# A change to a kernel

A Trainium2 kernel in Tile for eight cores. Each change is traced through the code before it is run; then its result is given, and at the end why.

## The inputs

From the reference program:

~~~python
kernel_name = 'mk_conv_preact_d1_conv_nchw64_01a86f'
~~~

The reference program's inputs, by name, type and shape, before any split over the cores:

~~~text
x: bfloat16 [2048, 64, 16, 16]
L0_conv_w_up: bfloat16 [64, 64, 4, 4]
L0_conv_b_up: bfloat16 [64]
L0_conv_w_left: bfloat16 [64, 64, 4, 4]
L0_conv_b_left: bfloat16 [64]
L0_conv_w_right: bfloat16 [64, 64, 4, 4]
L0_conv_b_right: bfloat16 [64]
~~~

## The kernel

This version passes the check below.

~~~python
import numpy as np
import concourse.bass as bass
from concourse import mybir
from concourse.libnrt import PhysicalAddress, logical_to_physical_core_id, get_dma_mask_from_physical
F32 = mybir.dt.float32
BF16 = mybir.dt.bfloat16
ACT = mybir.ActivationFunctionType
OP = mybir.AluOpType
ET = mybir.EngineType
N_ARMS = 128
ROUNDS = [2, 3, 3, 4, 5, 6, 6] + [8] * 14
OWN = 8
SMALL = 7
SLOTS = 4
STREAMS = 3
PF = 5
XBUFS = 7
WARM = {1: 3, 2: 8, 3: 5, 4: 5, 5: 5}
EARLY = (1, 2, 3, 4, 5)
ACT_STATS = 2
PER = sum(ROUNDS)
PER0 = sum(ROUNDS[:OWN])
assert 7 * PER + PER0 == 1024
TAPS = {
    "up": [(0, 0), (0, 1), (1, 1), (2, 1), (2, 2)],
    "left": [(1, 1), (2, 0), (2, 1), (2, 2), (3, 1)],
    "right": [(1, 1), (2, 1), (2, 2), (2, 3), (3, 3)],
}
CONVS = ["up", "left", "right"]
ORG = {"up": (0, 0), "left": (1, 0), "right": (1, 1)}
def out_mask():
    m = np.ones((16, 16), np.uint8)
    for i in range(9):
        m[i, 7 + i : 16] = 0
    for i in range(7):
        m[9 + i, 0 : i + 1] = 0
    m[0, 4:7] = 0
    m[1, 6:8] = 0
    for i, j in [(2, 8), (3, 9), (6, 12), (7, 13), (8, 14), (9, 14), (10, 14), (11, 15)]:
        m[i, j] = 0
    m[13:, 14:] = 0
    m[15, 13] = 0
    m[15, 7:9] = 0
    for i, j in [(13, 5), (14, 6), (8, 0), (9, 1), (7, 0), (3, 0)]:
        m[i, j] = 0
    m[0:3, 0:2] = 0
    m[0, 2] = 0
    return m
WRAPS = [
    (108, 120, [(13, -11, 2), (37, 37, 4)]),
    (139, 127, [(74, 74, 2)]),
    (23, 239, [(234, -198, 2), (20, 20, 4)]),
    (21, 249, [(247, -209, 2), (17, 17, 4)]),
    (82, 298, [(176, -256, 2)]),
    (73, 301, [(194, -262, 2)]),
]
def input_shard_spec():
    return {}
def view(ap, off, dims):
    return bass.AP(ap.tensor, ap.offset + off, [ap.ap[0], *dims])
class Arm:
    def __init__(self, arm):
        self.rank = arm.logical % 8
        base = arm.logical - self.rank
        phys = [logical_to_physical_core_id(base + q, arm.node_id_4) for q in range(8)]
        masks = [get_dma_mask_from_physical(phys[q], phys[0]) for q in range(8)]
        root = PhysicalAddress.from_phys(phys[0], node_id=arm.node_id_4)
        self.to_root = dict(pid=root.pnc, routing_id=root.rid, dma_engine_mask=masks[self.rank])
        self.incs = [bin(m).count("1") for m in masks]
def kernel(tc, ins, outs):
    nc = tc.nc
    x, out = ins["x"], outs[0]
    xv = x[:, :, :, :].rearrange("(j b) c h w -> (b c) j (h w)", b=2)
    ov = out[:, :, :, :].rearrange("(j b) c h w -> (b c) j (h w)", b=2)
    import ml_dtypes
    eye = nc.inline_tensor(np.eye(128, dtype=ml_dtypes.bfloat16), name="eye")
    mask = np.stack([out_mask()[ORG[n][0] :: 2, ORG[n][1] :: 2].flatten() for n in CONVS])
    mask = nc.inline_tensor(np.broadcast_to(mask[None], (128, 3, 64)).copy(), name="mask")
    R = len(ROUNDS)
    offs = [sum(ROUNDS[:k]) for k in range(R)]
    owns = [p if k < OWN else 0 for k, p in enumerate(ROUNDS)]
    def at(r, k, n=1):
        o = 7 * offs[k] + sum(owns[:k]) + (owns[k] + (r - 1) * ROUNDS[k] if r else 0)
        return slice(o, o + n * ROUNDS[k])
    with (
        tc.sbuf_pool(name="const", bufs=1) as cp,
        tc.sbuf_pool(name="xp", bufs=1) as xp,
        tc.sbuf_pool(name="recv", bufs=SLOTS) as rp,
        tc.sbuf_pool(name="small", bufs=4) as sp,
        tc.psum_pool(name="ps", bufs=2) as pp,
        tc.psum_pool(name="pst", bufs=1) as pt,
    ):
        scratch = rp.tile([128, 7 * 2048], BF16, name="recv")
        wsb = scratch[0:64, : 3 * 2048].rearrange("o (v f) -> o v f", v=3)
        bsb = cp.tile([128, 3, 2, 64], BF16, name="bsb")
        eyesb = cp.tile([128, 128], BF16, name="eyesb")
        msb = cp.tile([128, 3, 64], mybir.dt.uint8, name="msb")
        wl = cp.tile([128, 3, 5, 128], BF16, name="wl")
        ones = cp.tile([128, 512], BF16, name="ones")
        zeros = cp.tile([128, 512], BF16, name="zeros")
        warm = cp.tile([1, 1], F32, name="warm")
        eps = cp.tile([128, 1], F32, name="eps")
        ys = [cp.tile([128, 8, 18, 18], BF16, name=f"y{i}") for i in range(3)]
        xbuf = [xp.tile([128, 8, 256], BF16, name=f"xt{i}") for i in range(XBUFS)]
        xts = [cp.tile([128, P, 256], BF16, name=f"xs{k}") for k, P in enumerate(ROUNDS[:SMALL])]
        xts += [xbuf[i % XBUFS] for i in range(R - SMALL)]
        def load_w(eng, v):
            wd = ins["L0_conv_w_" + CONVS[v]][:, :, :, :].rearrange("o c h w -> o (c h w)")
            eng.dma_start(
                out=wsb[:, v].rearrange("o (b f) -> o b f", b=2),
                in_=bass.AP(wd.tensor, wd.offset, [wd.ap[0], [0, 2], wd.ap[1]]),
            )
        with tc.manual_schedule(engines={ET.SP}):
            for arm in tc.SwitchCoreId([ET.SP], n=N_ARMS):
                nc.sync.dma_start(out=xts[0][:], in_=xv[:, at(arm.logical % 8, 0)])
            nc.sync.dma_start(out=eyesb[:], in_=eye[:])
            load_w(nc.sync, 1)
            load_w(nc.sync, 0)
            for arm in tc.SwitchCoreId([ET.SP], n=N_ARMS):
                nc.sync.dma_start(out=xts[1][:], in_=xv[:, at(arm.logical % 8, 1)])
            load_w(nc.sync, 2)
            for arm in tc.SwitchCoreId([ET.SP], n=N_ARMS):
                r = arm.logical % 8
                for k in range(2, PF if r else OWN - 1):
                    nc.sync.dma_start(out=xts[k][:], in_=xv[:, at(r, k)])
        nc.gpsimd.dma_start(out=msb[:], in_=mask[:])
        nc.gpsimd.memset(bsb[:], 0.0)
        for v, n in enumerate(CONVS):
            bd = ins["L0_conv_b_" + n][:]
            nc.gpsimd.dma_start(out=bsb[0:1, v], in_=bass.AP(bd.tensor, bd.offset, [[0, 1], [0, 2], bd.ap[0]]))
        for y, j in [(ys[1], 0), (ys[2], 0), (ys[0], 2)]:
            nc.gpsimd.memset(view(y[:], j * 324, [[324, 8 - j], [17 * 18, 2], [1, 18]]), 0.0)
            nc.gpsimd.memset(view(y[:], j * 324, [[324, 8 - j], [18, 18], [17, 2]]), 0.0)
        def prepare():
            nc.vector.memset(zeros[:], 0.0)
            nc.vector.memset(ones[:], 1.0)
            nc.vector.memset(warm[:], 1.0)
            nc.vector.memset(eps[:], 1e-5)
            nc.scalar.activation(out=warm[:], in_=warm[:], func=ACT.Sqrt)
            nc.vector.memset(view(ys[0][:], 0, [[324, 2], [17 * 18, 2], [1, 18]]), 0.0)
            nc.vector.memset(wl[0:64, :, :, 64:128], 0.0)
            nc.vector.memset(view(ys[0][:], 0, [[324, 2], [18, 18], [17, 2]]), 0.0)
            nc.vector.memset(wl[64:128, :, :, 0:64], 0.0)
        def warmup(n):
            for _ in range(n):
                nc.tensor.matmul(heat[:], zeros[:, :128], zeros[:], start=True, stop=True)
        def weights(v):
            wps = pp.tile([128, 5, 64], BF16, name="wps", tag=f"cv{v}")
            for t, (a, b) in enumerate(TAPS[CONVS[v]]):
                src = view(wsb, v * 2048 + a * 4 + b, [[16, 128]])
                nc.tensor.transpose(wps[:, t], src, eyesb[0:64, 0:64])
            for p in (0, 64):
                half = (slice(p, p + 64), v, slice(None), slice(p, p + 64))
                if v < 2:
                    nc.scalar.copy(wl[half], wps[p : p + 64])
                else:
                    nc.vector.tensor_copy(wl[half], wps[p : p + 64])
        def stats(k):
            P, xt = ROUNDS[k], xts[k]
            if k == ACT_STATS:
                hs = sp.tile([128, 8, 2], F32, name="hs")
                junk = cp.tile([128, 256], BF16, name="junk")
                return hs, [
                    lambda j=j, i=i, func=func, scale=scale: nc.scalar.activation(
                        out=junk[:], in_=xt[:, j], func=func, scale=scale, accum_out=hs[:, j, i : i + 1]
                    )
                    for j in range(P)
                    for i, (func, scale) in enumerate([(ACT.Identity, 1 / 512), (ACT.Square, 512**-0.5)])
                ]
            st = sp.tile([128, 8, 2, 6], F32, name="st")
            return st, [lambda j=j: nc.vector.bn_stats(out=st[:, j, 0], in_=xt[:, j]) for j in range(P)]
        def moments(k, st):
            P = ROUNDS[k]
            mv = sp.tile([128, 8, 2], F32, name="mv")
            sd = sp.tile([128, 8], F32, name="sd")
            rstd = sp.tile([128, 8], F32, name="rstd")
            nmr = sp.tile([128, 8], F32, name="nmr")
            mean, var = mv[:, :P, 0], mv[:, :P, 1]
            sd, rstd, nmr = sd[:, :P], rstd[:, :P], nmr[:, :P]
            stt = nc.vector.scalar_tensor_tensor
            swap = [i ^ 1 for i in range(32)]
            if k == ACT_STATS:
                other = sp.tile([128, 8, 2], F32, name="other")
                before = [
                    lambda: nc.vector.stream_shuffle(out=other[:, :P], in_=st[:, :P], mask=swap),
                    lambda: nc.vector.tensor_tensor(out=mv[:, :P], in0=st[:, :P], in1=other[:, :P], op=OP.add),
                    lambda: stt(out=sd, in0=mean, scalar=-1.0, in1=mean, op0=OP.mult, op1=OP.mult),
                    lambda: nc.vector.tensor_tensor(out=sd, in0=var, in1=sd, op=OP.add),
                    lambda: nc.vector.tensor_scalar_max(out=var, in0=sd, scalar1=0.0),
                ]
            else:
                before = [
                    lambda: nc.vector.stream_shuffle(out=st[:, :P, 1], in_=st[:, :P, 0], mask=swap),
                    *(lambda j=j: nc.vector.bn_aggr(out=mv[:, j], in_=st[:, j]) for j in range(P)),
                ]
            sqrt = lambda: nc.scalar.activation(out=sd, in_=var, func=ACT.Sqrt, bias=eps[:])
            after = [
                lambda: nc.vector.reciprocal(rstd, sd),
                lambda: stt(out=nmr, in0=mean, scalar=-1.0, in1=rstd, op0=OP.mult, op1=OP.mult),
            ]
            return (rstd, nmr), before, sqrt, after
        def weave(one, two):
            for i in range(max(len(one), len(two))):
                for steps in (one, two):
                    if i < len(steps):
                        steps[i]()
        def normalize(k, rstd, nmr):
            P, xt, y = ROUNDS[k], xts[k], ys[k % 3]
            def one(j):
                y_j = y[:, j, 1:17, 1:17]
                x_j = xt[:, j].rearrange("p (h w) -> p h w", h=16)
                a, b = rstd[:, j : j + 1], nmr[:, j : j + 1]
                if k == 0:
                    nc.vector.tensor_scalar(out=y_j, in0=x_j, scalar1=a, scalar2=b, op0=OP.mult, op1=OP.add)
                else:
                    nc.scalar.activation(out=y_j, in_=x_j, func=ACT.Identity, bias=b, scale=a)
            return [lambda j=j: one(j) for j in range(P)]
        def wraps(k):
            P, y = ROUNDS[k], ys[k % 3]
            for i, (d, s, dims) in enumerate(WRAPS):
                copy = nc.vector.tensor_copy if k < 2 and i % 2 else nc.scalar.copy
                copy(
                    view(y[:], d, [[324, P], *([a, n] for a, _, n in dims)]),
                    view(y[:], s, [[324, P], *([b, n] for _, b, n in dims)]),
                )
        def convs(k):
            P, xt, y = ROUNDS[k], xts[k], ys[k % 3]
            pss = []
            for v, n in enumerate(CONVS):
                ps = pp.tile([128, 8, 8, 8], F32, name="cps", tag=f"cv{v}")
                pss.append(ps)
                r0, c0 = ORG[n]
                xo = view(xt[:], r0 * 16 + c0, [[256, P], [32, 8], [2, 8]])
                nc.tensor.matmul(ps[:, :P], eyesb[:], xo, start=True, stop=False)
                nc.tensor.matmul(
                    ps[:, :P], bsb[:, v].rearrange("a b o -> a (b o)"), ones[:, : P * 64], start=False, stop=False
                )
            for v, (n, ps) in enumerate(zip(CONVS, pss)):
                for t, (a, b) in enumerate(TAPS[n]):
                    rhs = view(y[:], a * 18 + b, [[324, P], [36, 8], [2, 8]])
                    nc.tensor.matmul(ps[:, :P], wl[:, v, t], rhs, start=False, stop=t == 4)
            return pss
        def adds(k, pss):
            P, xt = ROUNDS[k], xts[k]
            steps = []
            for v, n in enumerate(CONVS):
                r0, c0 = ORG[n]
                xo = view(xt[:], r0 * 16 + c0, [[256, P], [32, 8], [2, 8]])
                m = view(msb[:], v * 64, [[0, P], [8, 8], [1, 8]])
                steps.append(lambda xo=xo, m=m, ps=pss[v]: nc.vector.copy_predicated(xo, m, ps[:, :P]))
            return steps
        def exchange(k):
            P, xt, f = ROUNDS[k], xts[k], k + PF
            recv = rp.tile([128, 7 * 2048], BF16, name="recv")
            with tc.collective(
                replica_groups=[list(range(8))],
                shared_outs=[recv[:]],
                sems=2,
                alternate_barrier_sems=True,
                stream=f"s{k % STREAMS}",
            ) as cc:
                for arm in tc.SwitchCoreId([ET.Pool, ET.SP], n=N_ARMS):
                    me = Arm(arm)
                    r = me.rank
                    if r:
                        send = cc.remote_dma(
                            recv[:, (r - 1) * P * 256 : r * P * 256],
                            xt[:, :P].rearrange("p j f -> p (j f)"),
                            remote_sem=cc.sems[r // 4],
                            **me.to_root,
                        )
                        if f < R:
                            with tc.issue_after(send.ins):
                                nc.gpsimd.dma_start(out=xts[f][:, : ROUNDS[f]], in_=xv[:, at(r, f)])
                    else:
                        if OWN <= f < SMALL + XBUFS:
                            nc.gpsimd.memset(xts[f][:], 0.0)
                        cc.wait_entry_barrier(synchronizes=[recv[:]])
                        if k < OWN:
                            nc.sync.dma_start(out=ov[:, at(0, k)], in_=xt[:, :P])
                        if k == 0:
                            nc.sync.dma_start(out=xts[OWN - 1][:], in_=xv[:, at(0, OWN - 1)])
                        for sem, q, n in [(cc.sems[0], 1, 3), (cc.sems[1], 4, 4)]:
                            src = recv[:, (q - 1) * P * 256 : (q - 1 + n) * P * 256]
                            cc.wait_inc(sem, sum(me.incs[q : q + n]), acquire=[src])
                            nc.sync.dma_start(
                                out=ov[:, at(q, k, n)], in_=src.rearrange("p (j f) -> p j f", f=256)
                            )
        heat = pt.tile([128, 512], F32, name="heat")
        with tc.manual_schedule(engines={ET.PE, ET.DVE, ET.Activation}):
            prepare()
            warmup(8)
            st = {k: stats(k) for k in range(R)}
            mo = {}
            def bn(k):
                return st[k][1] if k < R else []
            def before(k):
                mo[k] = moments(k, st[k][0])
                return mo[k][1]
            weave(bn(0), [])
            weave(before(0), [])
            mo[0][2]()
            weights(1)
            weave(mo[0][3], [])
            warmup(1)
            weights(0)
            weave(normalize(0, *mo[0][0]), [])
            wraps(0)
            warmup(2)
            weights(2)
            warmup(2)
            weave(bn(1), [])
            add = adds(0, convs(0))
            weave(before(1), add)
            weave(bn(2)[:-1], [])
            mo[1][2]()
            weave(bn(2)[-1:], [])
            weave(mo[1][3], [])
            warmup(10)
            exchange(0)
            add = []
            for k in range(R):
                norm = normalize(k + 1, *mo[k + 1][0]) if k + 1 < R else []
                if k + 2 < R:
                    next_bn = bn(k + 3)
                    steps = before(k + 2)
                    _, _, sqrt, after = mo[k + 2]
                    if k == 0:
                        weave(steps, next_bn[:2])
                        weave(norm, [])
                        wraps(k + 1)
                        sqrt()
                        weave(next_bn[2:], [])
                        weave(after, [])
                    elif k in EARLY:
                        weave(steps, add)
                        weave(norm, [])
                        wraps(k + 1)
                        sqrt()
                        weave(next_bn[:1], [])
                        weave(after, next_bn[1:])
                    else:
                        n = len(next_bn) // 2
                        weave(steps, next_bn[:n])
                        weave(norm[:3], [])
                        sqrt()
                        weave(norm[3:], [])
                        wraps(k + 1)
                        weave(next_bn[n : n + 1], [])
                        weave(after, [])
                        weave(add, next_bn[n + 1 :])
                else:
                    weave(norm, [])
                    if norm:
                        wraps(k + 1)
                    weave(add, [])
                if k:
                    exchange(k)
                if k + 1 < R:
                    add = adds(k + 1, convs(k + 1))
                warmup(WARM.get(k + 1, 0))
~~~

## The check

Each version is built for the chip and then run in the instruction-level simulator with its race detector on. The run must end, and the outputs must be finite and agree with the reference within bounds. A version can fail by a data race, a semaphore race, a deadlock, NaN or inf, wrong values, a read of memory that it has not written, or a refusal by the build. The simulator fills memory that was never written with NaN and refuses most reads of bytes that still belong to an earlier tile. Tile gives a tile its slot at its first write; tiles of one tag take their slots in the order in which the code first writes them, while other ready work may be reordered; a deadlock over slots is found when the kernel is built.

## Change 1, to the kernel above

~~~diff
--- before.py
+++ after.py
@@ -17,7 +17,6 @@
 XBUFS = 7
 WARM = {1: 3, 2: 8, 3: 5, 4: 5, 5: 5}
 EARLY = (1, 2, 3, 4, 5)
-ACT_STATS = 2
 PER = sum(ROUNDS)
 PER0 = sum(ROUNDS[:OWN])
 assert 7 * PER + PER0 == 1024
@@ -27,6 +26,7 @@
     "right": [(1, 1), (2, 1), (2, 2), (2, 3), (3, 3)],
 }
 CONVS = ["up", "left", "right"]
+ORDER = (1, 0, 2)
 ORG = {"up": (0, 0), "left": (1, 0), "right": (1, 1)}
 def out_mask():
     m = np.ones((16, 16), np.uint8)
@@ -116,13 +116,10 @@
             nc.sync.dma_start(out=eyesb[:], in_=eye[:])
             load_w(nc.sync, 1)
             load_w(nc.sync, 0)
-            for arm in tc.SwitchCoreId([ET.SP], n=N_ARMS):
-                nc.sync.dma_start(out=xts[1][:], in_=xv[:, at(arm.logical % 8, 1)])
             load_w(nc.sync, 2)
             for arm in tc.SwitchCoreId([ET.SP], n=N_ARMS):
-                r = arm.logical % 8
-                for k in range(2, PF if r else OWN - 1):
-                    nc.sync.dma_start(out=xts[k][:], in_=xv[:, at(r, k)])
+                for k in range(1, PF):
+                    nc.sync.dma_start(out=xts[k][:], in_=xv[:, at(arm.logical % 8, k)])
         nc.gpsimd.dma_start(out=msb[:], in_=mask[:])
         nc.gpsimd.memset(bsb[:], 0.0)
         for v, n in enumerate(CONVS):
@@ -151,22 +148,12 @@
                 nc.tensor.transpose(wps[:, t], src, eyesb[0:64, 0:64])
             for p in (0, 64):
                 half = (slice(p, p + 64), v, slice(None), slice(p, p + 64))
-                if v < 2:
+                if v:
                     nc.scalar.copy(wl[half], wps[p : p + 64])
                 else:
                     nc.vector.tensor_copy(wl[half], wps[p : p + 64])
         def stats(k):
             P, xt = ROUNDS[k], xts[k]
-            if k == ACT_STATS:
-                hs = sp.tile([128, 8, 2], F32, name="hs")
-                junk = cp.tile([128, 256], BF16, name="junk")
-                return hs, [
-                    lambda j=j, i=i, func=func, scale=scale: nc.scalar.activation(
-                        out=junk[:], in_=xt[:, j], func=func, scale=scale, accum_out=hs[:, j, i : i + 1]
-                    )
-                    for j in range(P)
-                    for i, (func, scale) in enumerate([(ACT.Identity, 1 / 512), (ACT.Square, 512**-0.5)])
-                ]
             st = sp.tile([128, 8, 2, 6], F32, name="st")
             return st, [lambda j=j: nc.vector.bn_stats(out=st[:, j, 0], in_=xt[:, j]) for j in range(P)]
         def moments(k, st):
@@ -179,20 +166,10 @@
             sd, rstd, nmr = sd[:, :P], rstd[:, :P], nmr[:, :P]
             stt = nc.vector.scalar_tensor_tensor
             swap = [i ^ 1 for i in range(32)]
-            if k == ACT_STATS:
-                other = sp.tile([128, 8, 2], F32, name="other")
-                before = [
-                    lambda: nc.vector.stream_shuffle(out=other[:, :P], in_=st[:, :P], mask=swap),
-                    lambda: nc.vector.tensor_tensor(out=mv[:, :P], in0=st[:, :P], in1=other[:, :P], op=OP.add),
-                    lambda: stt(out=sd, in0=mean, scalar=-1.0, in1=mean, op0=OP.mult, op1=OP.mult),
-                    lambda: nc.vector.tensor_tensor(out=sd, in0=var, in1=sd, op=OP.add),
-                    lambda: nc.vector.tensor_scalar_max(out=var, in0=sd, scalar1=0.0),
-                ]
-            else:
-                before = [
-                    lambda: nc.vector.stream_shuffle(out=st[:, :P, 1], in_=st[:, :P, 0], mask=swap),
-                    *(lambda j=j: nc.vector.bn_aggr(out=mv[:, j], in_=st[:, j]) for j in range(P)),
-                ]
+            before = [
+                lambda: nc.vector.stream_shuffle(out=st[:, :P, 1], in_=st[:, :P, 0], mask=swap),
+                *(lambda j=j: nc.vector.bn_aggr(out=mv[:, j], in_=st[:, j]) for j in range(P)),
+            ]
             sqrt = lambda: nc.scalar.activation(out=sd, in_=var, func=ACT.Sqrt, bias=eps[:])
             after = [
                 lambda: nc.vector.reciprocal(rstd, sd),
@@ -210,7 +187,7 @@
                 y_j = y[:, j, 1:17, 1:17]
                 x_j = xt[:, j].rearrange("p (h w) -> p h w", h=16)
                 a, b = rstd[:, j : j + 1], nmr[:, j : j + 1]
-                if k == 0:
+                if k == 0 or (k, j) == (1, 0):
                     nc.vector.tensor_scalar(out=y_j, in0=x_j, scalar1=a, scalar2=b, op0=OP.mult, op1=OP.add)
                 else:
                     nc.scalar.activation(out=y_j, in_=x_j, func=ACT.Identity, bias=b, scale=a)
@@ -223,8 +200,8 @@
                     view(y[:], d, [[324, P], *([a, n] for a, _, n in dims)]),
                     view(y[:], s, [[324, P], *([b, n] for _, b, n in dims)]),
                 )
-        def convs(k):
-            P, xt, y = ROUNDS[k], xts[k], ys[k % 3]
+        def starts(k):
+            P, xt = ROUNDS[k], xts[k]
             pss = []
             for v, n in enumerate(CONVS):
                 ps = pp.tile([128, 8, 8, 8], F32, name="cps", tag=f"cv{v}")
@@ -235,16 +212,18 @@
                 nc.tensor.matmul(
                     ps[:, :P], bsb[:, v].rearrange("a b o -> a (b o)"), ones[:, : P * 64], start=False, stop=False
                 )
-            for v, (n, ps) in enumerate(zip(CONVS, pss)):
-                for t, (a, b) in enumerate(TAPS[n]):
+            return pss
+        def taps(k, pss):
+            P, y = ROUNDS[k], ys[k % 3]
+            for v in ORDER:
+                for t, (a, b) in enumerate(TAPS[CONVS[v]]):
                     rhs = view(y[:], a * 18 + b, [[324, P], [36, 8], [2, 8]])
-                    nc.tensor.matmul(ps[:, :P], wl[:, v, t], rhs, start=False, stop=t == 4)
-            return pss
+                    nc.tensor.matmul(pss[v][:, :P], wl[:, v, t], rhs, start=False, stop=t == 4)
         def adds(k, pss):
             P, xt = ROUNDS[k], xts[k]
             steps = []
-            for v, n in enumerate(CONVS):
-                r0, c0 = ORG[n]
+            for v in ORDER:
+                r0, c0 = ORG[CONVS[v]]
                 xo = view(xt[:], r0 * 16 + c0, [[256, P], [32, 8], [2, 8]])
                 m = view(msb[:], v * 64, [[0, P], [8, 8], [1, 8]])
                 steps.append(lambda xo=xo, m=m, ps=pss[v]: nc.vector.copy_predicated(xo, m, ps[:, :P]))
@@ -279,7 +258,8 @@
                         if k < OWN:
                             nc.sync.dma_start(out=ov[:, at(0, k)], in_=xt[:, :P])
                         if k == 0:
-                            nc.sync.dma_start(out=xts[OWN - 1][:], in_=xv[:, at(0, OWN - 1)])
+                            for g in range(PF, OWN):
+                                nc.sync.dma_start(out=xts[g][:], in_=xv[:, at(0, g)])
                         for sem, q, n in [(cc.sems[0], 1, 3), (cc.sems[1], 4, 4)]:
                             src = recv[:, (q - 1) * P * 256 : (q - 1 + n) * P * 256]
                             cc.wait_inc(sem, sum(me.incs[q : q + n]), acquire=[src])
@@ -306,16 +286,16 @@
             weights(0)
             weave(normalize(0, *mo[0][0]), [])
             wraps(0)
+            pss = starts(0)
             warmup(2)
             weights(2)
-            warmup(2)
+            taps(0, pss)
             weave(bn(1), [])
-            add = adds(0, convs(0))
-            weave(before(1), add)
-            weave(bn(2)[:-1], [])
+            weave(before(1), adds(0, pss))
             mo[1][2]()
-            weave(bn(2)[-1:], [])
+            weave(bn(2)[:1], [])
             weave(mo[1][3], [])
+            pss = starts(1)
             warmup(10)
             exchange(0)
             add = []
@@ -326,12 +306,13 @@
                     steps = before(k + 2)
                     _, _, sqrt, after = mo[k + 2]
                     if k == 0:
-                        weave(steps, next_bn[:2])
                         weave(norm, [])
+                        weave(bn(2)[1:], [])
+                        weave(steps, next_bn[:1])
                         wraps(k + 1)
                         sqrt()
-                        weave(next_bn[2:], [])
-                        weave(after, [])
+                        weave(next_bn[1:3], [])
+                        weave(after, next_bn[3:])
                     elif k in EARLY:
                         weave(steps, add)
                         weave(norm, [])
@@ -357,5 +338,8 @@
                 if k:
                     exchange(k)
                 if k + 1 < R:
-                    add = adds(k + 1, convs(k + 1))
+                    if k:
+                        pss = starts(k + 1)
+                    taps(k + 1, pss)
+                    add = adds(k + 1, pss)
                 warmup(WARM.get(k + 1, 0))
~~~

### Trace

1. Hunks in order.
 - `ACT_STATS` is deleted; `ORDER = (1, 0, 2)` is added.
 - SP preload: `xts[1]` moves after `load_w(nc.sync, 2)`; every rank loads k = 1..4. Rank 0 formerly loaded up to 6 there.
 - `weights`: v = 0 copies on DVE, v = 1, 2 on ACT (`if v:`).
 - `stats`/`moments`: the ACT path for k = 2, with `hs`, `junk` and `other`, is removed.
 - `normalize`: (1, 0) goes to DVE.
 - `convs` splits into `starts` (tags cv0..cv2, residual and bias matmuls) and `taps`; `adds` follows `ORDER`.
 - `exchange(0)`, rank 0: loads `xts[5]`, `[6]`, `[7]` rather than only `[7]`.
 - Prologue: `starts(0)` precedes `weights(2)`; `starts(1)` precedes `exchange(0)`; `bn(2)` splits 1 + 2.
 - Loop k = 0: `norm` first, `bn(3)` split 1, 2, 1; `starts(k + 1)` only if k.

2. Leftover names. `ACT_STATS` was read in `stats` and `moments`; both branches are gone. No `convs(` call remains: the prologue and the loop tail call `starts` and `taps`. In `adds`, `ps=pss[v]` is bound as a lambda default, so rebinding the outer `pss` cannot change it. Closed.

3. Who writes each `xts[k]` before its first read? For r ≠ 0: 0 by the first switch, 1..4 by `for k in range(1, PF)`, 5 and on by `f = k + PF` from `exchange(0)`. For rank 0: 0, then 1..4, then `for g in range(PF, OWN)` gives 5, 6, 7; k = 8..13 come from the Pool memset `OWN <= f < SMALL + XBUFS` (exchanges 3..8); k = 14..20 reuse `xbuf`. No index is dropped.
 Shapes: `xts[5]` and `[6]` are [128, 6, 256], and `at(0, 5)` has length `ROUNDS[5]` = 6, likewise 6. `xts[7]` is `xbuf[0]` with 8, and `at(0, 7)` has 8. All match.

4. Is `xts[5]` late on rank 0? Its first reader is `bn(5)`, issued as `next_bn` at k = 2. The load is in `exchange(0)`, traced before the loop, so the write precedes the read and Tile attaches the wait. On rank 0 SP stores `ov` for k = 0 (needs `adds(0)`), then issues three loads, all ahead of both `cc.wait_inc` calls in the printed text. Could that feed a cycle? Loads need `adds(0)`, through the store ahead of them; `adds(0)` needs only prologue work. Even if `bn(5)` waited for the whole switch, that needs peers' sends of round 0, which need the peers' own `adds(0)` and rank 0's entry into exchange 0. Nothing returns to `bn(5)`. No hang here.

5. Does `xts[5]` have two writers in one switch: SP on rank 0, Pool queue on the rest? One core executes one arm, so the two never run on the same core. The reader must be ordered after whichever ran. How Tile balances counts of untaken arms is not in the printed lines. The reader is traced after both writers. `xts[6]` has its writers in exchanges 0 and 1, and its reader `bn(6)` is at k = 3, after both. No unordered pair shows.

6. PSUM slots, two per tag, in first-write order.
 - cv1: wps(1) slot 0, cps(0) slot 1, cps(1) slot 0.
 - cv0: wps(0) slot 0, cps(0) slot 1, cps(1) slot 0.
 - cv2 is altered: cps(0) slot 0, then wps(2) slot 1, then cps(1) slot 1, cps(2) slot 0.
 `starts(1)` therefore needs wps(2) of cv2 to be freed, by the ACT copies that `taps(0)`, earlier on PE, already needs. cps(2) needs cps(0)'s slot, freed by the last `copy_predicated` of `adds(0)`; that is traced in `weave(before(1), adds(0, pss))`, before `pss = starts(1)`, and requires only `taps(0)`, earlier on PE. Middle trip k = 6: `starts(7)` needs slots of cps(5); `adds(5)` was made at the tail of k = 4 and woven in k = 5. At k = 19, `starts(20)` needs cps(18), read in k = 18. Six cv banks plus `heat` make seven of eight.

7. Do operations now inserted between `starts` and `taps` break an open accumulation? Between them for round 0 are `warmup(2)` into `heat` and five bf16 transposes into wps(2). The Trainium skill's PSUM page says `first_mm` clears bits across the whole 2 KiB bank, and a 2-byte transpose clears its bank too. wps(2) has slot 1 of cv2 while cps(0) v = 2 has slot 0: another bank. `heat` is its own bank. For round 1 only `warmup(10)` intervenes. Each group has `start=True` once in `starts` and `stop=t == 4` in `taps`; three groups sit in three banks. The sums stay whole.

8. Queue order, prologue.
 PE: weights(1), weights(0), starts(0), weights(2), taps(0), starts(1), taps(1).
 ACT: sqrt0, wl(1) copies, even wraps(0), wl(2) copies, sqrt1, norm(1) j = 1, 2, even wraps(1), sqrt2.
 DVE: bn0, before0, after0, wl(0) copies, norm0, odd wraps(0), bn1, before1 with adds0, bn2[0], after1, norm(1) j = 0, bn2[1:], before2 with bn3[0], odd wraps(1).
 adds0 waits for taps0, which waits for wl(2) on ACT, which waits behind even wraps(0), which wait for norm0 on DVE, earlier than adds0. sqrt1 needs before1; after1 needs sqrt1; bn2[0] between them needs only `xts[2]`. No arrow points backward.

9. Statistics of round 2. `bn(2)` has 3 entries: `[:1]`, then `[1:]`, both before `steps = before(2)` is woven, so the shuffle reads all of `st[:, :3, 0]`. `before(2)` is called earlier only to make the list and tiles. `bn(3)` has 4: [:1], [1:3], [3:]; each issued once, and finished before `before(3)` at k = 1. Tag `st`, 4 slots: st(4) is first written at k = 1 and takes st(0)'s slot, whose last reader was in `before(0)`. `rstd`/`nmr`: mo(4) at k = 2 takes mo(0)'s slot, read last by `normalize(0)`. Both fit.

10. `normalize(1)` j = 0 on DVE: `tensor_scalar` with two fp32 [128, 1] scalars of one dtype, SBUF input and output: the same form as round 0. `mo[1][3]` is issued before it. ACT writes j = 1, 2, and `wraps(1)` follows all three in trace order, crossing engines under Tile's waits. Legal, ordered.

11. Early residual read. `starts(1)` reads `xts[1]` on PE; the only later writer is `adds(1)`, which writes after `taps(1)` through its PSUM operand. For later rounds `starts(k + 1)` comes immediately before `taps(k + 1)`, before `adds(k + 1)` is issued. `bsb`, `ones`, `eyesb` have writers traced before `starts(0)`. Values match the old ones.

12. `ORDER` pairs `pss[v]`, `wl[:, v, t]`, `TAPS[CONVS[v]]`, `ORG[CONVS[v]]` and mask `v * 64` by one v. The origins (0,0), (1,0), (1,1) address disjoint pixels, so order of additions is free. `wl` copies changed engine only; ACT and DVE both read PSUM and write SBUF.

13. Weighing. The riskiest new access is rank 0's `xts[5]` load by SP beside Pool's in the same switch; it closes with `for g in range(PF, OWN)` standing before the `cc.wait_inc` calls and ahead of `bn(5)`. The cv2 slot reversal is closed by the wl(2) copies, which `taps(0)` needs, and `taps(0)` precedes `starts(1)`. No fault was found; the forecast is a pass, with the residual doubt on arm accounting.

Verdict before the run: it passes the check (chance of passing: 85 in 100).

### Result

The version passed the check.

## Why change 1 passed

A near version read memory that it had not written, or went out of bounds:

~~~text
concourse.bass_interp.WorkerFailure: Worker process crashed during simulation: 2 (exit code 1), 3 (exit code 1)
Worker 2 raised RuntimeError: Attempt to read data for sbuf tensor xs5_136 (id: 30) accessed memory that's uninitialized
(The other workers' errors are in this exception's `raised`, and on stderr.)
~~~

From that version to this one:

~~~diff
--- before.py
+++ after.py
@@ -259,6 +259,6 @@
                             nc.sync.dma_start(out=ov[:, at(0, k)], in_=xt[:, :P])
                         if k == 0:
-                            for f in range(PF, OWN):
-                                nc.sync.dma_start(out=xts[f][:], in_=xv[:, at(0, f)])
+                            for g in range(PF, OWN):
+                                nc.sync.dma_start(out=xts[g][:], in_=xv[:, at(0, g)])
                         for sem, q, n in [(cc.sems[0], 1, 3), (cc.sems[1], 4, 4)]:
                             src = recv[:, (q - 1) * P * 256 : (q - 1 + n) * P * 256]
~~~

The place where this could most easily have broken is the new load loop in rank 0's arm of `exchange(0)`. The arms of `tc.SwitchCoreId` are traced by one Python `for arm` loop, and `f = k + PF` is set once, before that loop. The other arms read it afterwards in `if f < R:` and `xts[f][:, : ROUNDS[f]]`. The passing version names its loop variable `g`, so `f` stays 5 for every arm.

In the near version `for f in range(PF, OWN)` rebinds the same local and leaves it at 7. Arms traced after a rank-0 arm then load `xts[7]` with `at(r, 7)`, and nothing loads `xts[5]` on those cores. The message fits: a worker other than rank 0's (likely ranks 1 and 2, the first to be reported) read tensor `xs5_136`, the name given by `name=f"xs{k}"`, as "uninitialized". Its first reader is likely `bn(5)`, whose `bn_stats` reads `xts[5]`; the message names no instruction.

The rule comes from the code and Python scoping, with the message showing the effect. The rest holds because rank 0 still gets rounds 1 to 4 from the preload and 5 to 7 from the loop, and because the wl(2) copies, which `taps(0)` needs, free wps(2)'s cv2 bank before `starts(1)` takes it.

On a chip. No chip run of this version is shown, and a pass in the simulator leaves that open.

The trace in hindsight. The forecast was right. Step 3 decided it: loads 1 to 4, then 5 to 7, then the memset for 8 to 13, recounted and correct. It relies on `f = k + PF` holding in all arms but never asks whether the new loop rebinds `f`, which is the real risk. Step 4 notes that the loads stand ahead of both `cc.wait_inc` calls, which is true but is no safeguard: by default that call executes nothing, and later uses of its `acquire=` slices, here the stores from `recv`, wait for the count. Step 13 leans on this: "it closes with `for g in range(PF, OWN)` standing before the `cc.wait_inc` calls" is false as the closing reason. The two writers are harmless because one core runs one arm and `bn(5)` is traced after both, as step 5 says; the rebinding that the name `g` avoids is not weighed there. The pass settles, in the simulator, the doubt on arm accounting.

To carry over. When a loop is added inside one arm of a Python-traced core switch, check that its variable does not reuse a name that was set before the switch and is read by arms traced later.
